# A change to a kernel

A Trainium2 kernel in Tile for eight cores. Each change is traced through the code before it is run; then its result is given, and at the end why.

## The inputs

From the reference program:

~~~python
kernel_name = 'mk_prb_d1_jaxref_r2_63489b'
~~~

The reference program's inputs, by name, type and shape, before any split over the cores:

~~~text
L0_attn_x: bfloat16 [8, 1024, 512]
L0_attn_W_in: bfloat16 [512, 2048]
L0_attn_conv_w: bfloat16 [1024, 1, 4]
L0_attn_conv_b: bfloat16 [1024]
L0_attn_W_x: bfloat16 [1024, 33]
L0_attn_A_log: bfloat16 [1024, 16]
L0_attn_D_param: bfloat16 [1024]
L0_attn_dt_bias: bfloat16 [1024]
L0_attn_W_out: bfloat16 [1024, 512]
L0_ffn_w_gate: bfloat16 [1408, 512]
L0_ffn_w_up: bfloat16 [1408, 512]
L0_ffn_w_down: bfloat16 [512, 1408]
~~~

## The kernel

This version passes the check below. Parts that the changes do not touch are left out, as marked.

~~~python
import bisect
import numpy as np
import concourse.bass as bass
from concourse import mybir
from concourse.libnrt import (
    PhysicalAddress,
    get_dma_mask_from_physical,
    logical_to_physical_core_id,
)
dt = mybir.dt
BF, F32, I32, U16 = dt.bfloat16, dt.float32, dt.int32, dt.uint16
AF = mybir.ActivationFunctionType
ALU = mybir.AluOpType
AX = mybir.AxisListType
GROUPS = [list(range(8))]
# ... lines 16 to 25 left out
def kernel(tc, ins, outs):
    nc = tc.nc
    out = outs[0]
    T, DM, DI, NS, NI = 1024, 512, 1024, 16, 1408
    KD = DI // 128
    KM = DM // 128
    TT = T // 128
    CH = 512
    CHUNKS = [(0, 512), (512, 384), (896, 128)]
    SG = 4
    JB = 88
    x_d = ins["L0_attn_x"]
    cD = nc.dram_tensor("c_rows", [NS, T], BF)
    zD = nc.dram_tensor("z_rows", [128, KD, T], BF)
    xcD = nc.dram_tensor("xc_rows", [128, KD, T], BF)
    ident_d = nc.inline_tensor(np.eye(128, dtype=np.float32), name="ident_f32")
    v, act, pool_e, pe, sp = nc.vector, nc.scalar, nc.gpsimd, nc.tensor, nc.sync
    with (
        tc.sbuf_pool(name="const", bufs=1) as cp,
        tc.psum_pool(name="ps", bufs=1) as pp,
    ):
        def bank(tag, dtype=F32, shape=None):
            bufs = {"g": 3, "bu": 3, "y": 2}[tag]
            if shape is None:
                shape = [128, 512] if dtype == F32 else [128, 1024]
            return pp.tile(shape, dtype, tag=tag, bufs=bufs, name="ps_" + tag)
        rot = [0]
        def anybank(dtype=F32, shape=None):
            rot[0] += 1
            return bank(["bu", "y", "bu", "y", "bu"][rot[0] % 5], dtype, shape)
        ident = cp.tile([128, 128], BF, name="ident")
        pool_e.dma_start(out=ident[:], in_=ident_d[:])
        ident32 = cp.tile([128, 128], F32, name="ident32")
        sp.dma_start(out=ident32[:], in_=ident_d[:])
        alog = cp.tile([128, KD * NS], BF, name="alog")
        Aneg = cp.tile([128, KD * NS], F32, name="Aneg")
        cb_b = cp.tile([128, KD], BF, name="cb_b")
        cbias = cp.tile([128, KD], F32, name="cbias")
# ... lines 64 to 67 left out
        wx = cp.tile([128, KD, 33], BF, name="wx")
        diagD = cp.tile([128, KD, 128], BF, name="diagD")
        state = cp.tile([128, KD * NS], BF, name="state")
        xqT = cp.tile([128, KM, T], BF, name="xqT")
        dtt = cp.tile([128, KD, T], BF, name="dtt")
        uT = cp.tile([128, TT, DI], BF, name="uT")
        uTv = uT[:].rearrange("p t (k q) -> p t k q", k=KD)
        Bt = cp.tile([128, TT, NS], F32, name="Bt")
        mine = cp.tile([128, 2112], BF, name="mine", tag="mine")
        def make_diag_b(c0, n, g):
            d = cp.tile([128, CH // 128, SG, 128], BF, name="dB", bufs=NS // SG)
            for t in range(n // 128):
                if c0 == 0 and g >= 2:
                    pool_e.tensor_tensor(
                        d[:, t],
                        ident[:].unsqueeze(1).to_broadcast([128, SG, 128]),
                        Bt[:, t, g * SG : g * SG + SG].unsqueeze(2).to_broadcast([128, SG, 128]),
                        ALU.mult,
                    )
                    continue
                for s in range(SG):
                    scal = Bt[:, c0 // 128 + t, g * SG + s : g * SG + s + 1]
                    if c0 == 0:
                        v.tensor_scalar(d[:, t, s, :], ident[:], scal, None, ALU.mult)
                    else:
                        act.activation(d[:, t, s, :], ident[:], AF.Copy, scale=scal)
            return d
        def load_c(c0, n, g):
            b = cp.tile([128, SG, CH], BF, name="cB", bufs=NS // SG)
            sp.dma_start(out=b[:, :, 0:n], in_=cD[g * SG : g * SG + SG, c0 : c0 + n].partition_broadcast(128))
            return b
        front_pool = tc.sbuf_pool(name="front", bufs=1, side="right")
        fp = front_pool.__enter__()
        if True:
            early_pool = tc.sbuf_pool(name="early", bufs=1)
            ep = early_pool.__enter__()
            xin = ep.tile([128, TT, DM], BF, name="xin")
            for h in range(4):
                sp.dma_start(
                    out=xin[:, 2 * h : 2 * h + 2, :],
                    in_=x_d[0, 256 * h : 256 * h + 256, :].rearrange("(a p) f -> p a f", p=128),
# ... lines 109 to 114 stand in the diff
            sp.dma_start(out=db_b[:], in_=ins["L0_attn_dt_bias"].rearrange("(p k) -> p k", k=KD))
            sp.dma_start(out=dp_b[:], in_=ins["L0_attn_D_param"].rearrange("(p k) -> p k", k=KD))
            sp.dma_start(out=wx[:], in_=ins["L0_attn_W_x"].rearrange("(p k) s -> p k s", k=KD))
            wgu = ep.tile([88, 4, DM], BF, name="wgu")
            sp.dma_start(out=wgu[:, 0:2, :], in_=ins["L0_ffn_w_gate"].rearrange("(e p) f -> p e f", p=88))
# ... lines 120 to 136 stand in the diff
                v.bn_stats(stats[:, t, :], xin[:, t, :])
                v.bn_aggr(mv[:, t, :], stats[:, t, :])
            def ln_sqrt(hs):
                act.activation(rstd[:, hs], mv[:, hs, 1], AF.Sqrt, bias=eps[:])
            def ln_rec(hs):
# ... lines 142 to 148 stand in the diff
                for k in range(KM):
                    pe.transpose(tp[:, k, :], S["xnb", t][:, 128 * k : 128 * k + 128], ident[:])
                del S["xnb", t]
            def ln_ev(t):
                v.tensor_copy(xnT[:, :, 128 * t : 128 * t + 128], S.pop(("lt", t))[:])
            ev(0, v.memset, eps[:], 1e-5)
            for t in range(TT):
                ev(11 + 0.75 * t, ln_stats, t)
            for h in range(4):
                b = 11 + 1.5 * h
                hs = slice(2 * h, 2 * h + 2)
                ev(b + 1.6, ln_sqrt, hs)
                ev(b + 2.2, ln_rec, hs)
                for i in range(2):
                    ev(b + 2.6 + 0.6 * i, ln_norm, 2 * h + i)
                    ev(b + 3.4 + 0.6 * i, ln_tr, 2 * h + i)
                    ev(b + 4.0 + 0.6 * i, ln_ev, 2 * h + i)
            def small():
# ... lines 167 to 173 stand in the diff
                    cw_b[:, k].unsqueeze(2).to_broadcast([128, 4, 128]),
# ... lines 175 to 208 stand in the diff
                    ep.tile([128, 32], F32, name=tg + "q_r", bufs=2)[0:P, 0:nb],
                    ep.tile([128, 512], F32, name=tg + "q_v", bufs=nbuf)[0:P, 0 : nb * 16],
                    ep.tile([128, 512], F32, name=tg + "q_m", bufs=nbuf)[0:P, 0 : nb * 16],
                )
            t3 = lambda a: a.rearrange("p (b j) -> p b j", j=16)
            over = lambda a: a.unsqueeze(2).to_broadcast([a.shape[0], a.shape[1], 16])
            def q_scale(key, src):
                scale, rinv, va, ma = S[key]
                v.tensor_reduce(scale, t3(src), axis=AX.X, op=ALU.max, apply_absolute_value=True)
                v.tensor_scalar(scale, scale, 1.0 / 6.0, 1e-12, ALU.mult, ALU.max)
                v.reciprocal(rinv, scale)
                v.tensor_scalar(rinv, rinv, TIE, None, ALU.mult)
            def q_div(key, src, eng):
                scale, rinv, va, ma = S[key]
                eng.tensor_tensor(t3(va), t3(src), over(rinv), ALU.mult)
            def q_magic(key):
                scale, rinv, va, ma = S[key]
                v.tensor_scalar(ma.bitcast(I32), va.bitcast(I32), 0x7F800000, None, ALU.bitwise_and)
                v.tensor_scalar(ma, ma, 1.0, MAGIC, ALU.max, ALU.mult)
            def q_round(key, dst, eng):
                scale, rinv, va, ma = S.pop(key)
                eng.tensor_tensor(va, va, ma, ALU.add)
                eng.tensor_tensor(va, va, ma, ALU.subtract)
                eng.tensor_tensor(dst, t3(va), over(scale), ALU.mult)
            mgu = mine[:, 0:1408].rearrange("p (k m j b) -> p k m j b", k=KM, m=2, j=16)
            wdq = ep.tile([64, 16, JB], BF, name="wdq")
            def wq(i):
                src = wgu[:, i, :] if i < 4 else wd[:, 512 * (i - 4) : min(512 * (i - 3), NI)]
                P, nb = (88, 32) if i < 4 else (64, min(32, JB - 32 * (i - 4)))
                if i < 4:
                    S["wgq", i] = ep.tile([88, DM], BF, name="wgq", bufs=2)
# ... lines 240 to 249 left out
            def wq_tr(m):
                tp = S["wt", m] = bank("g", BF, [128, KM, 2, 88])
                for k in range(KM):
                    for e in range(2):
                        pe.transpose(tp[:, k, e, :], S["wgq", 2 * m + e][:, 128 * k : 128 * k + 128], ident[0:88, 0:88])
            def wq_ev(m):
                tp = S.pop(("wt", m))
                for k in range(KM):
                    v.tensor_copy(
                        mgu[:, k, m].rearrange("p j b -> p b j"),
                        tp[:, k].rearrange("p e q -> p (e q)").rearrange("p (b j) -> p b j", j=16),
                    )
            def wd_tr():
                tp = S["wdt"] = bank("g", BF, [128, 11, 64])
                wdqf = wdq[:].rearrange("p j b -> p (j b)")
                for q in range(11):
                    pe.transpose(tp[:, q, :], wdqf[:, 128 * q : 128 * q + 128], ident[0:64, 0:64])
            def wd_ev():
                v.tensor_copy(mine[:, 1408:2112].rearrange("p (q n) -> p q n", n=64), S.pop("wdt")[:])
# ... lines 269 to 276 left out
            def xq_in(t):
                xnf = S["xnf", t] = ep.tile([128, DM], F32, name="xnf", bufs=2)
                act.activation(xnf[:], xin[:, t, :], AF.Identity, scale=rstd[:, t : t + 1], bias=nmr[:, t : t + 1])
                q_tiles(("xq", t), 32, 128, "x", 2)
            def xq_round(t):
                S["xqd", t] = ep.tile([128, DM], BF, name="xq", bufs=2)
                q_round(("xq", t), t3(S["xqd", t][:]), pool_e)
            def xq_tr(t):
                tp = S["xt", t] = bank("g", BF, [128, KM, 128])
                for k in range(KM):
                    pe.transpose(tp[:, k, :], S["xqd", t][:, 128 * k : 128 * k + 128], ident[:])
                del S["xqd", t]
            def xq_ev(t):
                act.copy(xqT[:, :, 128 * t : 128 * t + 128], S.pop(("xt", t))[:])
            for t in range(TT):
                b = 23 + 6.0 * t
                key = ("xq", t)
                ev(b, xq_in, t)
                ev(b + 1.5, lambda t=t, key=key: q_scale(key, S["xnf", t][:]))
                ev(b + 3.2, lambda t=t, key=key: q_div(key, S.pop(("xnf", t))[:], pool_e))
                ev(b + 5.5, q_magic, key)
                ev(b + 7.5, xq_round, t)
# ... lines 299 to 379 stand in the diff
                    ident[:].unsqueeze(1).to_broadcast([128, KD, 128]),
# ... lines 381 to 405 stand in the diff
            SLOT_US = {512: 1.5, 384: 0.9, 256: 0.6, 128: 0.34}
            stime = [0.0]
            for ci, _, _, _ in slots:
                stime.append(stime[-1] + SLOT_US[CHUNKS[ci][1]])
            events = {}
            def at(slot, fn):
                events.setdefault(max(slot, 0), []).append(fn)
            def at_us(t, fn):
                at(min(bisect.bisect_left(stime, t), len(slots) + 40), fn)
            dBs = {(0, g): dB0[g] for g in range(NG)}
            cBs, dAs, bus, hhs, yps, xts, zts, ygs, obs = {}, {}, {}, {}, {}, {}, {}, {}, {}
            ffn_t = {}
            def ctx(ci):
                c0, n = CHUNKS[ci]
                return c0, n, slice(c0, c0 + n), n // 128, c0 // 128
            def do_exp(j):
                ci, k, g, si = slots[j]
                c0, n, cs, nt, T0 = ctx(ci)
                col = k * NS + g * SG + si
                x = int(ci > 0)
                dA = cp.tile([128, CH], BF, name="dA", bufs=LEXP + 1)
                act.activation(dA[:, 0 : n + x], dtt[:, k, c0 - x : c0 + n], AF.Exp, scale=Aneg[:, col : col + 1])
                dAs[j] = dA
            def lbu(j):
                return LBU + 2 if j >= NSL - PER + 30 else LBU
            def do_bu(j):
                ci, k, g, si = slots[j]
                c0, n, cs, nt, T0 = ctx(ci)
                x = int(ci > 0)
                bu = bank("bu" if lbu(j) == LBU or j % 5 < 3 else "g")
                if x:
                    col = k * NS + g * SG + si
                    pe.matmul(bu[:, 0:1], ident[:], state[:, col : col + 1], start=True, stop=True)
                for t in range(nt):
                    pe.matmul(bu[:, x + 128 * t : x + 128 * t + 128], uTv[:, T0 + t, k, :], dBs[ci, g][:, t, si, :], start=True, stop=True)
                bus[j] = bu
            def do_scan(j):
                ci, k, g, si = slots[j]
                c0, n, cs, nt, T0 = ctx(ci)
                x = int(ci > 0)
                if si == 0:
                    hhs[j // SG] = cp.tile([128, SG, CH], BF, name="hh", bufs=4)
                v.tensor_tensor_scan(
                    hhs[j // SG][:, si, 0 : n + x], dAs.pop(j)[:, 0 : n + x], bus.pop(j)[:, 0 : n + x],
                    0.0, ALU.mult, ALU.add,
                )
            def do_hc(G):
                ci, k, g, _ = slots[G * SG]
                c0, n, cs, nt, T0 = ctx(ci)
                x = int(ci > 0)
                hh = hhs[G][:, :, x : n + x]
                if ci + 1 < len(CHUNKS):
                    pool_e.tensor_copy(state[:, k * NS + g * SG : k * NS + g * SG + SG], hh[:, :, n - 1])
                final = G >= len(slots) // SG - 2
                (v if final else pool_e).tensor_tensor(hh, hh, cBs[ci, g][:, :, 0:n], ALU.mult)
            def do_yacc(G, si):
                ci, k, g, _ = slots[G * SG]
                c0, n, cs, nt, T0 = ctx(ci)
                if g == 0 and si == 0:
                    yps[ci, k] = bank("y")
                    pe.matmul(yps[ci, k][:, 0:n], diagD[:, k, :], xts.pop((ci, k))[:, 0:n], start=True, stop=False)
                pe.matmul(yps[ci, k][:, 0:n], ident[:], hhs[G][:, si, int(ci > 0) : n + int(ci > 0)], start=False, stop=(g == NG - 1 and si == SG - 1))
                if si == SG - 1:
                    hhs.pop(G)
# ... lines 470 to 483 stand in the diff
                sp.dma_start(out=xts[ci, k][:, 0:n], in_=xcD[:, k, cs])
            def do_load_z(ci, k):
                c0, n, cs, nt, T0 = ctx(ci)
                zts[ci, k] = cp.tile([128, CH], BF, name="ztl", bufs=2)
                sp.dma_start(out=zts[ci, k][:, 0:n], in_=zD[:, k, cs])
            def do_loads_all(ci):
                c0, n, cs, nt, T0 = ctx(ci)
                xa = mp.tile([128, KD, n], BF, name="xa", tag="hg", bufs=2)
                sp.dma_start(out=xa[:], in_=xcD[:, :, cs])
                za = mp.tile([128, KD, n], BF, name="za", tag="hu", bufs=2)
                sp.dma_start(out=za[:], in_=zD[:, :, cs])
                for k in range(KD):
                    xts[ci, k], zts[ci, k] = xa[:, k, :], za[:, k, :]
            def ffn_mm(t, u):
                jg, m = u // 2, u % 2
                if u == 0:
                    ffn_t[t] = {
                        "h0": mp.tile([128, NI], BF, name="hg", bufs=2),
                        "h1": mp.tile([128, NI], BF, name="hu", bufs=2),
                    }
                ps = bank("g")
                for k in range(KM):
                    pe.matmul(ps[:, 0:352], xqT[:, k, 128 * t : 128 * t + 128], ev_gu[:, k, m, 4 * jg : 4 * jg + 4], start=(k == 0), stop=(k == KM - 1))
                ffn_t[t]["ps", u] = ps
            def ffn_ev(t, u):
                jg, m = u // 2, u % 2
                act.copy(ffn_t[t][f"h{m}"][:, 352 * jg : 352 * jg + 352], ffn_t[t].pop(("ps", u))[:, 0:352])
            def ffn_silu(t):
                act.activation(ffn_t[t]["h0"][:], ffn_t[t]["h0"][:], AF.Silu)
            def ffn_q1(t):
                d = ffn_t[t]
                hb = d["hb"] = mp.tile([128, NI], BF, name="hb", bufs=1)
                v.tensor_tensor(hb[:], d["h0"][:], d["h1"][:], ALU.mult)
            def ffn_q2(t):
                d = ffn_t[t]
                ha = d["ha"] = d["h1"]
                m1 = d["m1"] = mp.tile([128, 704], BF, name="m1", bufs=1)
                v.tensor_scalar(ha[:].bitcast(U16), d["hb"][:].bitcast(U16), 0x7FFF, None, ALU.bitwise_and)
                v.tensor_tensor(m1[:], ha[:, 0:704], ha[:, 704:], ALU.max)
            def ffn_q3(t):
                d = ffn_t[t]
                m1 = d["m1"]
                m2 = mp.tile([128, 352], BF, name="m2", bufs=1)
# ... lines 527 to 529 left out
                sc = d["sc"] = mp.tile([128, JB], BF, name="sc", bufs=2)
                v.tensor_scalar(sc[:], m2[:, 0:88], 1.0 / 6.0, 1e-12, ALU.mult, ALU.max)
            j3 = lambda a: a.rearrange("p (j b) -> p j b", b=JB)
            def ffn_q5(t):
                d = ffn_t[t]
                rc = mp.tile([128, JB], BF, name="rc", bufs=1)
                with nc.allow_low_precision(reason="the bf16 reciprocal multiplies bf16 values"):
                    v.reciprocal(rc[:], d["sc"][:])
                hv = d["hv"] = mp.tile([128, NI], BF, name="hv", bufs=2)
                v.tensor_tensor(j3(hv[:]), j3(d["hb"][:]), rc[:].unsqueeze(1).to_broadcast([128, 16, JB]), ALU.mult)
            def ffn_q6(t):
                d = ffn_t[t]
                hm = d["hm"] = mp.tile([128, NI], BF, name="hm", bufs=1)
                v.tensor_scalar(hm[:].bitcast(U16), d["hv"][:].bitcast(U16), 0x7F80, None, ALU.bitwise_and)
                v.tensor_scalar(hm[:], hm[:], 1.0, 96.0, ALU.max, ALU.mult)
            def ffn_q7(t, op):
                d = ffn_t[t]
                pool_e.tensor_tensor(d["hv"][:], d["hv"][:], d["hm"][:], op)
            def ffn_q8(t):
                d = ffn_t[t]
                v.tensor_tensor(j3(d["hv"][:]), j3(d["hv"][:]), d["sc"][:].unsqueeze(1).to_broadcast([128, 16, JB]), ALU.mult)
            def ffn_tr(t, h):
                d = ffn_t[t]
                if h == 0:
                    d["hT"] = mp.tile([128, 11, 128], BF, name="hT", bufs=1)
                    d["xr"] = mp.tile([128, DM], BF, name="xr", bufs=1)
                    sp.dma_start(out=d["xr"][:], in_=x_d[0, 128 * t : 128 * t + 128, :])
                q0, q1 = ((0, 6), (6, 11))[h]
                tp = d["tp", h] = bank("g", BF, [128, 6, 128])
                for q in range(q0, q1):
                    pe.transpose(tp[:, q - q0, :], d["hv"][:, 128 * q : 128 * q + 128], ident[:])
            def ffn_trc(t, h):
                d = ffn_t[t]
                q0, q1 = ((0, 6), (6, 11))[h]
                act.copy(d["hT"][:, q0:q1, :], d.pop(("tp", h))[:, 0 : q1 - q0, :])
            def ffn_dn(t, i):
                d = ffn_t[t]
                if i == 0:
                    d["po"] = bank("g")
                for q in range(4 * i, min(4 * i + 4, 11)):
                    pe.matmul(d["po"][:], d["hT"][:, q, :], ev_d[:, q], start=(q == 0), stop=False)
                if i == 2:
# ... lines 572 to 584 stand in the diff
                act.copy(obs[ci][:, t, :], obs.pop((ci, t))[:])
            def deliver(ci):
                c0, n, cs, nt, T0 = ctx(ci)
                ob = obs[ci]
                gath = ap.tile([128, 8, CH // 128, DM], BF, name="gath", tag="big")
                with tc.collective(replica_groups=GROUPS, shared_outs=[gath[:]], sems=1, stream=f"out{ci}") as cc:
                    for arm in tc.SwitchCoreId([mybir.EngineType.Pool], n=128):
                        r = arm.logical % 8
                        root = logical_to_physical_core_id(arm.logical - r, arm.node_id_4)
                        rpa = PhysicalAddress.from_phys(root, node_id=arm.node_id_4)
                        if r:
                            cc.remote_dma(
                                gath[:, r, 0:nt], ob[:, 0:nt], remote_sem=cc.sems[0], pid=rpa.pnc, routing_id=rpa.rid,
                                dma_engine_mask=get_dma_mask_from_physical(int(arm) % 128, root),
                            )
                        else:
                            cc.wait_entry_barrier(synchronizes=[gath[:]])
                            m = 0
                            for q in range(1, 8):
                                qp = logical_to_physical_core_id(arm.logical + q, arm.node_id_4)
                                m += bin(get_dma_mask_from_physical(qp, root)).count("1")
                            cc.wait_inc(cc.sems[0], m, acquire=[gath[:]])
                pid = nc.sync.partition_id()
                o_v = out[:, cs, :].rearrange("r (t p) f -> r p t f", p=128)
# ... lines 609 to 614 stand in the diff
                G = j // SG
                if si == 0 and g == 0:
                    if ci < 2:
                        at(j - 18, lambda ci=ci, k=k: do_loads(ci, k))
                        at(j - 3, lambda ci=ci, k=k: do_load_z(ci, k))
                    elif k == 0:
                        at(PER + 60, lambda ci=ci: do_loads_all(ci))
                if k == 0 and si == 0:
                    if ci:
                        def mk(ci=ci, g=g):
                            c0, n = CHUNKS[ci]
                            dBs[ci, g] = make_diag_b(c0, n, g)
                        at(j - 16 + SG - LBU + 1, mk)
                    at(j - 16 + 8 if ci else 0, lambda ci=ci, g=g: cBs.__setitem__((ci, g), load_c(CHUNKS[ci][0], CHUNKS[ci][1], g)))
                if si == SG - 1:
                    at(j + 1, lambda G=G: do_hc(G))
# ... lines 631 to 638 stand in the diff
                    at_us(b + 2.4 * u, lambda t=t, u=u: ffn_mm(t, u))
                    at_us(b + 2.4 * u + 2.5, lambda t=t, u=u: ffn_ev(t, u))
                at_us(b + 24.5, lambda t=t: ffn_silu(t))
                for i, f in enumerate((ffn_q1, ffn_q2, ffn_q3, ffn_q5, ffn_q6)):
                    at_us(b + 30 + 1.5 * i, lambda t=t, f=f: f(t))
                at_us(b + 40, lambda t=t: ffn_q7(t, ALU.add))
                at_us(b + 46, lambda t=t: ffn_q7(t, ALU.subtract))
                at_us(b + 54, lambda t=t: ffn_q8(t))
                for h in range(2):
                    at_us(b + 57 + 1.5 * h, lambda t=t, h=h: ffn_tr(t, h))
                    at_us(b + 59 + 1.5 * h, lambda t=t, h=h: ffn_trc(t, h))
                for i in range(3):
                    at_us(b + 63 + 1.5 * i, lambda t=t, i=i: ffn_dn(t, i))
                at_us(b + 69, lambda t=t: ffn_out(t))
            for ci, (c0, n) in enumerate(CHUNKS):
                nt = n // 128
# ... lines 655 to 699 stand in the diff
                        for j in range(LEXP):
                            do_exp(j)
                        for j in range(LBU):
                            do_bu(j)
                    for j in range(j0, j1):
                        if j + LEXP < NSL:
                            do_exp(j + LEXP)
                        for i in range(j, min(j + 8, NSL)):
                            if i - lbu(i) == j:
                                do_bu(i)
                        if j < NSL:
# ... lines 711 to 724 stand in the diff
~~~

## The check

Each version is built for the chip and then run in the instruction-level simulator with its race detector on. The run must end, and the outputs must be finite and agree with the reference within bounds. A version can fail by a data race, a semaphore race, a deadlock, NaN or inf, wrong values, a read of memory that it has not written, or a refusal by the build. The simulator fills memory that was never written with NaN and refuses most reads of bytes that still belong to an earlier tile. Tile gives a tile its slot at its first write; tiles of one tag take their slots in the order in which the code first writes them, while other ready work may be reordered; a deadlock over slots is found when the kernel is built. The race detector takes semaphore waits and drains, with what follows from them, as order. Queue order serves between TensorE's matmuls and transposes, except in the row-tile case below; on another engine it does not order a compute instruction's write after an earlier compute instruction's read, whatever the distance. It also counts as data races, when nothing orders them, two engines on one PSUM bank and 32-partition quadrant, reads included; two matmuls from different row tiles of one tiling mode into one bank and quadrant; and two Pool instructions in which different Q7 cores both read or both write the same 16 partitions, the cores being counted from each operand's start partition. A wait on an engine's compute instruction covers its earlier compute instructions. Most reads of SBUF or PSUM bytes last written under another tensor's name are refused, padding included.

## Change 1, to the kernel above

~~~diff
--- before.py
+++ after.py
@@ -109,6 +109,7 @@
                 )
             win_d = ins["L0_attn_W_in"].rearrange("(k p) n -> p k n", p=128)
             winx = fp.tile([128, KM, DI], BF, name="win")
+            winz = fp.tile([128, KM, DI], BF, name="winz")
             sp.dma_start(out=winx[:], in_=win_d[:, :, 0:DI])
             sp.dma_start(out=cw_b[:], in_=ins["L0_attn_conv_w"].rearrange("(p k) o c -> p k (o c)", k=KD))
             sp.dma_start(out=cb_b[:], in_=ins["L0_attn_conv_b"].rearrange("(p k) -> p k", k=KD))
@@ -120,17 +121,26 @@
             sp.dma_start(out=wgu[:, 2:4, :], in_=ins["L0_ffn_w_up"].rearrange("(e p) f -> p e f", p=88))
             wd = ep.tile([64, NI], BF, name="wd")
             sp.dma_start(out=wd[:], in_=ins["L0_ffn_w_down"][:, :])
+            sp.dma_start(out=winz[:], in_=win_d[:, :, DI:])
             sp.dma_start(out=alog[:], in_=ins["L0_attn_A_log"].rearrange("(p k) s -> p (k s)", k=KD))
             plan = []
+            later = []
+            TS = 47.0
             def ev(t, fn, *args):
-                plan.append((t, len(plan), fn, args))
+                if t >= TS:
+                    later.append((int((t - TS) / 0.95), fn, args))
+                else:
+                    plan.append((t, len(plan), fn, args))
+            def sl(slot, fn, *args):
+                later.append((slot, fn, args))
             xnT = fp.tile([128, KM, T], BF, name="xnT")
             stats = fp.tile([128, TT, 6], F32, name="stats")
             mv = fp.tile([128, TT, 2], F32, name="mv")
             rstd = fp.tile([128, TT], F32, name="rstd")
             nmr = fp.tile([128, TT], F32, name="nmr")
             eps = fp.tile([128, 1], F32, name="eps")
-            xc = fp.tile([128, KD, T], BF, name="xc")
+            halo = fp.tile([128, KD, 4], BF, name="halo")
+            xcs = {}
             wxv = winx[:].rearrange("p m (q k) -> p m k q", k=KD)
             S = {}
             def ln_stats(t):
@@ -142,7 +152,7 @@
                 v.reciprocal(rstd[:, hs], rstd[:, hs])
                 v.scalar_tensor_tensor(nmr[:, hs], mv[:, hs, 0], -1.0, rstd[:, hs], ALU.mult, ALU.mult)
             def ln_norm(t):
-                xnb = S["xnb", t] = ep.tile([128, DM], BF, name="xnb", bufs=3)
+                xnb = S["xnb", t] = ep.tile([128, DM], BF, name="xnb", bufs=2)
                 act.activation(xnb[:], xin[:, t, :], AF.Identity, scale=rstd[:, t : t + 1], bias=nmr[:, t : t + 1])
             def ln_tr(t):
                 tp = S["lt", t] = bank("g", BF, [128, KM, 128])
@@ -167,7 +177,7 @@
                 v.tensor_copy(cbias[:], cb_b[:])
                 v.tensor_copy(dbias[:], db_b[:])
             def conv_w(k):
-                cwd = S["cwd", k] = ep.tile([128, 4, 128], BF, name="cwd", bufs=5)
+                cwd = S["cwd", k] = ep.tile([128, 4, 128], BF, name="cwd", bufs=8)
                 pool_e.tensor_tensor(
                     cwd[:],
                     ident[:].unsqueeze(1).to_broadcast([128, 4, 128]),
@@ -175,34 +185,46 @@
                     ALU.mult,
                 )
             def xb_mm(k, c):
-                ps = S["xb", k, c] = anybank()
+                if k == 0:
+                    xcs[c] = fp.tile([128, KD, 512], BF, name="xc", bufs=1)
+                ps = S["xb", k, c] = anybank() if c == 0 else bank("g")
                 for m in range(KM):
                     pe.matmul(ps[:], wxv[:, m, k, :], xnT[:, m, 512 * c : 512 * c + 512], start=(m == 0), stop=(m == KM - 1))
             def xb_ev(k, c):
+                xbp = S["xbp", k, c] = ep.tile([128, 516], BF, name="xbp", bufs=3)
+                if c:
+                    pool_e.tensor_copy(xbp[:, 0:4], halo[:, k, :])
+                else:
+                    v.memset(xbp[:, 0:4], 0.0)
+                act.copy(xbp[:, 4:516], S.pop(("xb", k, c))[:])
                 if c == 0:
-                    S["xbp", k] = ep.tile([128, T + 4], BF, name="xbp", bufs=3)
-                    v.memset(S["xbp", k][:, 0:4], 0.0)
-                act.copy(S["xbp", k][:, 4 + c * 512 : 516 + c * 512], S.pop(("xb", k, c))[:])
+                    pool_e.tensor_copy(halo[:, k, :], xbp[:, 512:516])
             def xb_conv(k, c):
-                ps2 = S["cv", k, c] = anybank()
-                xbp, cwd = S["xbp", k], S["cwd", k]
+                ps2 = S["cv", k, c] = anybank() if c == 0 else bank("g")
+                xbp, cwd = S.pop(("xbp", k, c)), S["cwd", k]
                 for j in range(4):
-                    pe.matmul(ps2[:], cwd[:, j, :], xbp[:, 1 + j + c * 512 : 513 + j + c * 512], start=(j == 0), stop=(j == 3))
+                    pe.matmul(ps2[:], cwd[:, j, :], xbp[:, 1 + j : 513 + j], start=(j == 0), stop=(j == 3))
                 if c:
-                    del S["xbp", k], S["cwd", k]
+                    del S["cwd", k]
             def xb_silu(k, c):
-                act.activation(xc[:, k, 512 * c : 512 * c + 512], S.pop(("cv", k, c))[:], AF.Silu, bias=cbias[:, k : k + 1])
+                act.activation(xcs[c][:, k, :], S.pop(("cv", k, c))[:], AF.Identity if c else AF.Silu, bias=cbias[:, k : k + 1])
+            def xb_silu1(h):
+                act.activation(xcs[1][:, 4 * h : 4 * h + 4, :], xcs[1][:, 4 * h : 4 * h + 4, :], AF.Silu)
             ev(19.0, small)
             X0 = 19.0
-            for i in range(2 * KD):
-                k, c = i // 2, i % 2
-                b = X0 + 2 * i
-                if c == 0:
-                    ev(14 + k if k < 5 else b - 11, conv_w, k)
-                ev(b, xb_mm, k, c)
-                ev(b + 1.2, xb_ev, k, c)
-                ev(b + 4.5, xb_conv, k, c)
-                ev(b + 5.7, xb_silu, k, c)
+            for k in range(KD):
+                b = X0 + 2 * k
+                ev(14 + k, conv_w, k)
+                ev(b, xb_mm, k, 0)
+                ev(b + 1.2, xb_ev, k, 0)
+                ev(b + 4.5, xb_conv, k, 0)
+                ev(b + 5.7, xb_silu, k, 0)
+                sl(9 + 2 * k, xb_mm, k, 1)
+                sl(10 + 2 * k, xb_ev, k, 1)
+                sl(12 + 2 * k, xb_conv, k, 1)
+                sl(13 + 2 * k, xb_silu, k, 1)
+            for h in range(2):
+                sl(28, xb_silu1, h)
             def q_tiles(key, nb, P, tg, nbuf):
                 S[key] = (
                     ep.tile([128, 32], F32, name=tg + "q_s", bufs=2)[0:P, 0:nb],
@@ -299,81 +321,83 @@
                 ev(b + 14.5, xq_tr, t)
                 ev(b + 16.5, xq_ev, t)
             def wx_dt(c):
-                ps = S["dt", c] = bank("y")
+                ps = S["dt", c] = bank("y" if c == 0 else "g")
                 for k in range(KD):
-                    pe.matmul(ps[:], wx[:, k, 32:33].to_broadcast([128, 128]), xc[:, k, 512 * c : 512 * c + 512], start=(k == 0), stop=(k == KD - 1))
+                    pe.matmul(ps[:], wx[:, k, 32:33].to_broadcast([128, 128]), xcs[c][:, k, :], start=(k == 0), stop=(k == KD - 1))
             def wx_b(c):
-                psb = S["b", c] = bank("bu")
+                psb = S["b", c] = bank("bu" if c == 0 else "g")
                 for t in range(4):
                     for k in range(KD):
-                        pe.matmul(psb[:, NS * t : NS * t + NS], xc[:, k, 512 * c + 128 * t : 512 * c + 128 * t + 128], wx[:, k, 0:NS], start=(k == 0), stop=(k == KD - 1))
+                        pe.matmul(psb[:, NS * t : NS * t + NS], xcs[c][:, k, 128 * t : 128 * t + 128], wx[:, k, 0:NS], start=(k == 0), stop=(k == KD - 1))
             def wx_bev(c):
                 act.copy(Bt[:, 4 * c : 4 * c + 4, :], S.pop(("b", c))[:, 0 : 4 * NS].rearrange("p (t s) -> p t s", s=NS))
             def wx_c(c):
-                psc = S["c", c] = bank("bu")
+                psc = S["c", c] = bank("bu" if c == 0 else "g")
                 for k in range(KD):
-                    pe.matmul(psc[0:NS, :], wx[:, k, NS : 2 * NS], xc[:, k, 512 * c : 512 * c + 512], start=(k == 0), stop=(k == KD - 1))
+                    pe.matmul(psc[0:NS, :], wx[:, k, NS : 2 * NS], xcs[c][:, k, :], start=(k == 0), stop=(k == KD - 1))
             def wx_cev(c):
                 crow = fp.tile([NS, 512], BF, name="crow", bufs=1)
                 act.copy(crow[:], S.pop(("c", c))[0:NS, :])
                 sp.dma_start(out=cD[:, 512 * c : 512 * c + 512], in_=crow[:])
-            def ld_winz():
-                S["winz"] = fp.tile([128, KM, DI], BF, name="win")
-                sp.dma_start(out=S["winz"][:], in_=win_d[:, :, DI:])
-            WX = X0 + 2 * 2 * KD + 5
-            ev(WX - 0.5, ld_winz)
-            for c in range(2):
-                b = WX + 2.2 * c
-                ev(b, wx_dt, c)
-            ev(WX + 4.4, wx_b, 0)
-            ev(WX + 6.6, wx_bev, 0)
-            ev(WX + 6.4, wx_c, 0)
-            ev(WX + 9, wx_cev, 0)
-            ZB = WX + 8.6
-            ev(ZB + 8.2, wx_b, 1)
-            ev(ZB + 11, wx_bev, 1)
-            ev(ZB + 10.5, wx_c, 1)
-            ev(ZB + 13, wx_cev, 1)
-            zs = S["zs"] = fp.tile([128, KD, 512], BF, name="zs", bufs=1)
-            wz = lambda m, k: S["winz"][:].rearrange("p m (q k) -> p m k q", k=KD)[:, m, k, :]
-            def zb_mm(k):
-                ps = S["z", k] = bank("bu")
+            WX = X0 + 2 * KD + 3.2
+            ev(WX, wx_dt, 0)
+            ev(WX + 2.1, wx_b, 0)
+            ev(WX + 3.6, wx_bev, 0)
+            ev(WX + 4.0, wx_c, 0)
+            ev(WX + 6.5, wx_cev, 0)
+            sl(30, wx_dt, 1)
+            sl(33, wx_b, 1)
+            sl(35, wx_bev, 1)
+            sl(35, wx_c, 1)
+            sl(38, wx_cev, 1)
+            wz = lambda m, k: winz[:].rearrange("p m (q k) -> p m k q", k=KD)[:, m, k, :]
+            def z_mm(k, c):
+                ps = S["z", k] = bank("g")
                 for m in range(KM):
-                    pe.matmul(ps[:], wz(m, k), xnT[:, m, 0:512], start=(m == 0), stop=(m == KM - 1))
-            def zb_silu(k):
-                act.activation(zs[:, k, :], S.pop(("z", k))[:], AF.Silu)
-                if k % 4 == 3:
-                    sp.dma_start(out=zD[:, k - 3 : k + 1, 0:512], in_=zs[:, k - 3 : k + 1, :])
-            for k in range(KD):
-                ev(ZB + k, zb_mm, k)
-                ev(ZB + k + 1.2, zb_silu, k)
+                    pe.matmul(ps[:], wz(m, k), xnT[:, m, 512 * c : 512 * c + 512], start=(m == 0), stop=(m == KM - 1))
+            def z_ev(k, c):
+                if k == 0:
+                    S["zs", c] = fp.tile([128, KD, 512], BF, name="zs", bufs=1)
+                act.copy(S["zs", c][:, k, :], S.pop(("z", k))[:])
+            def z_silu(h, c):
+                hs = slice(4 * h, 4 * h + 4)
+                act.activation(S["zs", c][:, hs, :], S["zs", c][:, hs, :], AF.Silu)
+                sp.dma_start(out=zD[:, hs, 512 * c : 512 * c + 512], in_=S["zs", c][:, hs, :])
+            for c, s0 in ((0, 0), (1, 29)):
+                for k in range(KD):
+                    sl(s0 + k, z_mm, k, c)
+                    sl(s0 + k + 2, z_ev, k, c)
+                for h in range(2):
+                    sl(s0 + 11, z_silu, h, c)
             def sp_xc(c):
-                sp.dma_start(out=xcD[:, :, 512 * c : 512 * c + 512], in_=xc[:, :, 512 * c : 512 * c + 512])
+                sp.dma_start(out=xcD[:, :, 512 * c : 512 * c + 512], in_=xcs[c][:])
             def soft(c, k):
                 act.activation(dtt[:, k, 512 * c : 512 * c + 512], S["dt", c][:], AF.Softplus, bias=dbias[:, k : k + 1])
             def u_mul(c, k):
                 u = S["u", c, k] = fp.tile([128, 512], BF, name="u", bufs=2)
-                v.tensor_tensor(u[:], dtt[:, k, 512 * c : 512 * c + 512], xc[:, k, 512 * c : 512 * c + 512], ALU.mult)
+                v.tensor_tensor(u[:], dtt[:, k, 512 * c : 512 * c + 512], xcs[c][:, k, :], ALU.mult)
             def u_tr(c, k):
                 u = S.pop(("u", c, k))
-                tp = S["ut", c, k] = bank("bu", BF, [128, 4, 128])
+                tp = S["ut", c, k] = bank("bu" if c == 0 else "g", BF, [128, 4, 128])
                 for t in range(4):
                     pe.transpose(tp[:, t, :], u[:, 128 * t : 128 * t + 128], ident[:])
             def u_ev(c, k):
                 v.tensor_copy(uTv[:, c * 4 : c * 4 + 4, k, :], S.pop(("ut", c, k))[:])
-            SB = ZB + 9.4
-            for c in range(2):
-                for k in range(KD):
-                    b = SB + 0.6 * k + 5.0 * c
-                    ev(b, soft, c, k)
-                    ev(b + 0.9, u_mul, c, k)
-                    ev(b + 1.6, u_tr, c, k)
-                    ev(b + 2.4, u_ev, c, k)
-                ev(SB + 5 + c, sp_xc, c)
+            SB = WX + 2.4
+            for k in range(KD):
+                b = SB + 0.6 * k
+                for o, f in ((0, soft), (0.9, u_mul), (1.6, u_tr), (2.4, u_ev)):
+                    plan.append((b + o, len(plan), f, (0, k)))
+                sl(41, soft, 1, k)
+                sl(42 + k // 2, u_mul, 1, k)
+                sl(42 + k // 2, u_tr, 1, k)
+                sl(43 + k // 2, u_ev, 1, k)
+            ev(TS, sp_xc, 0)
+            sl(44, sp_xc, 1)
             def a_exp():
                 act.activation(Aneg[:], alog[:], AF.Exp)
                 v.tensor_scalar(Aneg[:], Aneg[:], -1.0, None, ALU.mult)
-            ev(SB + 10.2, a_exp)
+            plan.append((TS + 1, len(plan), a_exp, ()))
             def diag_d():
                 pool_e.tensor_tensor(
                     diagD[:],
@@ -381,25 +405,15 @@
                     dp_b[:].unsqueeze(2).to_broadcast([128, KD, 128]),
                     ALU.mult,
                 )
-            ev(70, diag_d)
+            ev(23, diag_d)
             dB0 = {}
             for g in range(NS // SG):
-                ev(WX + 9.5 + 3.0 * g, lambda g=g: dB0.__setitem__(g, make_diag_b(0, CHUNKS[0][1], g)))
+                ev(WX + 4.5 + g, lambda g=g: dB0.__setitem__(g, make_diag_b(0, CHUNKS[0][1], g)))
             ET = mybir.EngineType
             with tc.manual_schedule(engines={ET.PE, ET.Activation, ET.DVE, ET.Pool}):
                 for _, _, fn, args in sorted(plan, key=lambda e: e[:2]):
                     fn(*args)
-            early_pool.__exit__(None, None, None)
-            main_pool = tc.sbuf_pool(name="main", bufs=1, reuse_waits="tile")
-            ap = main_pool.__enter__()
-            every = ap.tile([128, 8, 2112], BF, name="every", tag="big")
-            with tc.collective(replica_groups=GROUPS, shared_outs=[every[:]], sems=1) as cc:
-                cc.remote_dma_broadcast_einops(every[:], mine[:], remote_sem=cc.sems[0], repeat="R p f -> S p R f")
-                cc.wait_inc(cc.sems[0], 16, acquire=[every[:]])
-            ev_gu = every[:, :, 0:1408].rearrange("p r (k m j b) -> p k m j r b", k=KM, m=2, j=16)
-            ev_d = every[:, :, 1408:2112].rearrange("p r (q n) -> p q r n", n=64)
-            ffnx = ap.tile([128, TT, DM], F32, name="ffnx")
-            pools = [None]
+            pools = [None, None]
             NG = NS // SG
             slots = [(ci, k, g, si) for ci in range(len(CHUNKS)) for k in range(KD) for g in range(NG) for si in range(SG)]
             PER = KD * NS
@@ -470,14 +484,14 @@
             def do_yg(ci, k):
                 c0, n, cs, nt, T0 = ctx(ci)
                 if k == 0:
-                    pool, tag = ((pools[0], "ygA"), (ap, "ygB"))[ci % 2]
-                    ygs[ci] = pool.tile([128, KD, n], BF, name=f"yg{ci}", tag=tag, bufs=1)
+                    tag = ("ygA", "ygB")[ci % 2]
+                    ygs[ci] = pools[1].tile([128, KD, n], BF, name=f"yg{ci}", tag=tag, bufs=1)
                 yg, yp, zt = ygs[ci][:, k, 0:n], yps.pop((ci, k))[:, 0:n], zts.pop((ci, k))[:, 0:n]
-                if ci == 0 or k == KD - 1:
+                if ci != 1 or k == KD - 1:
                     v.tensor_tensor(yg, yp, zt, ALU.mult)
                 else:
                     act.copy(yg, yp)
-                    v.tensor_tensor(yg, yg, zt, ALU.mult)
+                    at(16 * KD * ci + 16 * k + 32, lambda: v.tensor_tensor(yg, yg, zt, ALU.mult))
             def do_loads(ci, k):
                 c0, n, cs, nt, T0 = ctx(ci)
                 xts[ci, k] = cp.tile([128, CH], BF, name="xtl", bufs=2)
@@ -572,13 +586,13 @@
                     pe.matmul(d["po"][:], ident[:], d["xr"][:], start=False, stop=True)
             def ffn_out(t):
                 act.copy(ffnx[:, t, :], ffn_t.pop(t)["po"][:])
-            def wo_mm(ci, t, k0, k1):
-                po = obs.get((ci, t))
-                if po is None:
-                    po = obs[ci, t] = bank("g")
-                    pe.matmul(po[:], ident32[:], ffnx[:, ctx(ci)[4] + t, :], start=True, stop=False)
-                for k in range(k0, k1):
-                    pe.matmul(po[:], ygs[ci][:, k, 128 * t : 128 * t + 128], wout[:, k, :], start=False, stop=(k == KD - 1))
+            def wo_start(ci, t, q):
+                if q == 0:
+                    obs[ci, t] = bank("g")
+                qs = slice(128 * q, 128 * q + 128)
+                pe.matmul(obs[ci, t][:, qs], ident32[:], ffnx[:, ctx(ci)[4] + t, qs], start=True, stop=False)
+            def wo_mm(ci, t, k):
+                pe.matmul(obs[ci, t][:], ygs[ci][:, k, 128 * t : 128 * t + 128], wout[:, k, :], start=False, stop=(k == KD - 1))
             def wo_add(ci, t):
                 if t == 0:
                     obs[ci] = cp.tile([128, CH // 128, DM], BF, name="ob", tag="mine")
@@ -609,6 +623,7 @@
                 sp.dma_start(out=o_v[0], in_=ob[:, 0:nt])
                 for r in range(1, 8):
                     sp.dma_start(out=o_v[r], in_=gath[:, r, 0:nt], cond=(pid < 1))
+            PH1, PH2 = 38, 48
             NSL = len(slots)
             LEXP, LBU = 6, 2
             for j, (ci, k, g, si) in enumerate(slots):
@@ -631,8 +646,8 @@
                     for i in range(SG):
                         at(j + SG + 4 + i, lambda G=G, i=i: do_yacc(G, i))
                     if g == NG - 1:
-                        at(j + 2 * SG + 5, lambda ci=ci, k=k: do_yg(ci, k))
-            t0, PT = 20.0, 20.0
+                        at(max(j + 2 * SG + 5, PH1), lambda ci=ci, k=k: do_yg(ci, k))
+            t0, PT, WO1 = 72.0, 18.0, 100
             for t in range(TT):
                 b = t0 + PT * t
                 for u in range(8):
@@ -655,45 +670,31 @@
                 if ci == 0:
                     j0 = PER + 2 * SG + 6
                     for t in range(nt):
-                        for k in range(-1, KD):
-                            at(j0 + 8 * t + max(k, 0), lambda ci=ci, t=t, k=k: wo_mm(ci, t, max(k, 0), k + 1))
+                        for q in range(4):
+                            at(j0 + 8 * t + q, lambda ci=ci, t=t, q=q: wo_start(ci, t, q))
+                        for k in range(KD):
+                            at(j0 + 8 * t + 3 + (k + 1) // 2, lambda ci=ci, t=t, k=k: wo_mm(ci, t, k))
                         at(j0 + 8 * t + 10, lambda ci=ci, t=t: wo_add(ci, t))
                     j1 = j0 + 8 * nt + 6
                     at_us(max(stime[j1], t0 + PT * 7 + 73), lambda ci=ci: deliver(ci))
-                elif ci + 1 < len(CHUNKS):
+                else:
+                    js = ci * PER + (WO1 if ci == 1 else 24)
+                    for t in range(nt):
+                        for q in range(4):
+                            at(js + 4 * t + q, lambda ci=ci, t=t, q=q: wo_start(ci, t, q))
+                    js += 4 * nt
                     for k in range(KD):
                         for t in range(nt):
-                            jj = max(ci * PER + 50 + nt * k + t, ci * PER + 16 * k + 15 + 2 * SG + 11 + t)
-                            at(jj, lambda ci=ci, t=t, k=k: wo_mm(ci, t, k, k + 1))
+                            jj = max(js + nt * k + t, ci * PER + 16 * k + 15 + 2 * SG + 11 + t)
+                            at(jj, lambda ci=ci, t=t, k=k: wo_mm(ci, t, k))
                     for t in range(nt):
-                        at(jj + 4 + t, lambda ci=ci, t=t: wo_add(ci, t))
+                        at(jj + (4 if ci == 1 else 0) + t, lambda ci=ci, t=t: wo_add(ci, t))
                     at(jj + 6 + nt, lambda ci=ci: deliver(ci))
-                else:
-                    for k in range(KD):
-                        jj = ci * PER + 16 * k + 15 + 2 * SG + 8
-                        for t in range(nt):
-                            at(jj, lambda ci=ci, t=t, k=k: wo_mm(ci, t, k, k + 1))
-                    for t in range(nt):
-                        at(NSL + 40 + t, lambda ci=ci, t=t: wo_add(ci, t))
-                    at(NSL + 50, lambda ci=ci: deliver(ci))
-            def z_mm(k):
-                ps = zps[k] = bank("g")
-                for m in range(KM):
-                    pe.matmul(ps[:], wz(m, k), xnT[:, m, 512:1024], start=(m == 0), stop=(m == KM - 1))
-            def z_ev(k):
-                if k == 0:
-                    zps["t"] = fp.tile([128, KD, 512], BF, name="zs", bufs=1)
-                act.copy(zps["t"][:, k, :], zps.pop(k)[:])
-            def z_silu(h):
-                hs = slice(4 * h, 4 * h + 4)
-                act.activation(zps["t"][:, hs, :], zps["t"][:, hs, :], AF.Silu)
-                sp.dma_start(out=zD[:, hs, 512:1024], in_=zps["t"][:, hs, :])
-            zps = {}
-            for k in range(KD):
-                at(k + 1, lambda k=k: z_mm(k))
-                at(k + 3, lambda k=k: z_ev(k))
-            for h in range(2):
-                at(4 * h + 7, lambda h=h: z_silu(h))
+            early_events = {}
+            for slot, fn, args in later:
+                early_events.setdefault(slot, []).append(lambda fn=fn, args=args: fn(*args))
+            for slot, fns in early_events.items():
+                events[slot] = fns + events.get(slot, [])
             def run(j0, j1):
                 with tc.manual_schedule(engines={ET.PE, ET.Activation, ET.DVE, ET.Pool}):
                     if j0 == 0:
@@ -711,14 +712,24 @@
                             do_scan(j)
                         for fn in events.pop(j, ()):
                             fn()
-            PH1 = 13
             run(0, PH1)
+            early_pool.__exit__(None, None, None)
+            main_pool = tc.sbuf_pool(name="main", bufs=1, reuse_waits="tile")
+            ap = pools[1] = main_pool.__enter__()
+            every = ap.tile([128, 8, 2112], BF, name="every", tag="big")
+            with tc.collective(replica_groups=GROUPS, shared_outs=[every[:]], sems=1) as cc:
+                cc.remote_dma_broadcast_einops(every[:], mine[:], remote_sem=cc.sems[0], repeat="R p f -> S p R f")
+                cc.wait_inc(cc.sems[0], 16, acquire=[every[:]])
+            ev_gu = every[:, :, 0:1408].rearrange("p r (k m j b) -> p k m j r b", k=KM, m=2, j=16)
+            ev_d = every[:, :, 1408:2112].rearrange("p r (q n) -> p q r n", n=64)
+            run(PH1, PH2)
             front_pool.__exit__(None, None, None)
             mid_pool = tc.sbuf_pool(name="mid", bufs=1, side="right", reuse_waits="tile")
             mp = mid_pool.__enter__()
             pools[0] = mp
+            ffnx = mp.tile([128, TT, DM], F32, name="ffnx")
             wout = mp.tile([128, KD, DM], BF, name="wout")
             sp.dma_start(out=wout[:], in_=ins["L0_attn_W_out"].rearrange("(p k) n -> p k n", k=KD))
-            run(PH1, max(NSL, max(events) + 1))
+            run(PH2, max(NSL, max(events) + 1))
             mid_pool.__exit__(None, None, None)
             main_pool.__exit__(None, None, None)
~~~

### Trace

1. The diff, hunk by hunk.
   - `winz` becomes its own `fp` tile, loaded early on `sp`.
   - `ev` sends times from `TS = 47.0` on to `later`; `sl` adds slot entries; `halo` and `xcs` replace `xc`.
   - `xnb` goes to 2 bufs and `cwd` to 8.
   - `xb_*`: half 0 stays in the plan, half 1 moves to slots 9 to 28 with `g` banks.
   - `wx_*`, `z_*`, `soft`, `u_*`, `sp_xc`: half 1, and all of z, move to slots. `zb_mm`, `zb_silu` and `ld_winz` are removed.
   - The `early`/`main` pool switch moves to slot `PH1 = 38`, the `front`/`mid` switch to `PH2 = 48`; `ffnx` moves to `mp`.
   - `do_yg` is held to slot 38 or later, and its multiply for chunk 1 is deferred.
   - `wo_start` preloads the residual in 128-column quarters; `wo_mm`, `t0`, `PT` and the delivery slots change.
   - `later` is merged into `events`, ahead of the existing entries of each slot.

2. `xc` with one buffer: does half 1 overwrite half 0 too soon? `xcs[1]` is first written by `xb_silu(0, 1)` at slot 13. The readers of `xcs[0]` are `wx_dt`, `wx_b`, `wx_c` (38.2 to 42.2), `u_mul(0, k)` (up to 40.6 + 4.2 + 0.9 = 45.7) and `sp_xc(0)`. The last has `ev(TS, ...)`, so it goes to slot 0. All come before slot 13, and Tile makes the new tile's first write wait for their release. Closed.

3. `halo`: who writes it before `xb_ev(k, 1)` reads it? `pool_e.tensor_copy(halo[:, k, :], xbp[:, 512:516])` runs in the plan for every k, the last at 33 + 1.2 = 34.2. The first read is at slot 10. In `xbp`, columns 4 to 515 hold 512 tokens, so columns 512 to 515 are the last four of half 0. The taps `1 + j : 513 + j` reach column 515 at j = 3. Closed.

4. `g` banks, three slots: can slots 29 to 41 deadlock? `wx_dt(1)` holds one from 30 until `soft(1, 7)` at 41. At slot 33 z tiles 2 and 3 and dt are held when `wx_b(1)` wants a fourth. `z_ev(2)` on ScalarE frees it and needs only `z_mm(2)`, earlier on TensorE. Next, `z_mm(4)` waits for `z_ev(3)`, `xq_tr(7)` at 34 for `wx_bev(1)`, and `wx_c(1)` at 35 for `xq_ev(7)` at 36. Each release rests on TensorE work already issued, and the `do_exp` and scan in between need `bu` tiles issued two slots ahead. The printed lines show no cycle. The times of the weight transposes are left out, so their share stays open.

5. `wo_start` starts four groups in one bank, one `start=True` per 128-column quarter. Does a later start spoil an earlier quarter? The Trainium skill's PSUM page says that `first_mm` clears the bits of the whole bank on the written quadrants but not the data. A later matmul without it overwrites where the bit is clear. After quarter q = 3, the bits of quarters 0 to 2 are therefore clear again, unless another write sets them. The first `wo_mm(ci, t, 0)` would then overwrite the residual of columns 0 to 383 and add only in the last quarter. On a chip this would be a fault of values, late in the run.

6. cD and xcD: is each row written before it is loaded? `wx_cev(0)` is at 38.2 + 6.5 = 44.7, in the plan. `load_c` for chunk 0 is at slot 0, after the plan. `do_loads(0, 0)` is at `max(0 - 18, 0)` = slot 0 and reads `xcD[:, 0, 0:512]`. `sp_xc(0)` is also in slot 0, but `events[slot] = fns + events.get(slot, [])` puts it in front. Closed.

7. zD gets the same question. The old `zb_silu` stored half 0 at the end of the plan, before slot 0; it is gone. The only writer now is `z_silu(h, c)`, with `sl(s0 + 11, z_silu, h, c)`. Half 0 is stored at slot 11 and half 1 at slot 40. The reader for chunks 0 and 1 is unchanged: `at(j - 3, lambda ci=ci, k=k: do_load_z(ci, k))`.
   - k = 0: j = 0, slot `max(-3, 0)` = 0.
   - k = 1: j = 16, slot 13, after 11.
   - k = 7: j = 112, slot 109.
   - Chunk 1, k = 0: j = 128, slot 125, after 40.

   So only `do_load_z(0, 0)` is early. At slot 0 it issues `sp.dma_start(out=zts[ci, k][:, 0:n], in_=zD[:, k, cs])` for `zD[:, 0, 0:512]`, eleven slots before any store to those bytes.

8. Can anything put the store first? The merge orders entries inside one slot only, and `run` pops slot 0 before slot 11. Tile takes dependencies from the order in which the code issues accesses, so the load is the earlier access and the store at slot 11 has to wait for it. `zD` is a plain `nc.dram_tensor` with no initial contents, and no printed line writes it earlier. The load therefore takes bytes never written.

9. What follows from those bytes? `do_yg(0, 0)` at slot 38 takes `zts.pop((0, 0))` and, for chunk 0, runs `v.tensor_tensor(yg, yp, zt, ALU.mult)`. The fill is NaN, so `yg` for k = 0 would be NaN and reach `wo_mm` for every row of chunk 0.

10. The remaining places, briefly. `do_yg` at slot 38 runs in `run(PH1, PH2)`, after `pools[1]` is set. The printed uses of `ep` tiles in slots end at `xq_ev(7)` in slot 36. The uses of `fp` tiles end at `u_ev(1, 7)` in slot 46, below 48. `ffnx` in `mp` is first written after 72 us, later than slot 48 at 1.5 us a slot (72 us), where the event falls in the last phase. The space totals cannot be formed from the printed lines.

11. Weighing. The early load of `zD[:, 0, 0:512]` is certain on every schedule and is met at slot 0. The bank starts of step 5 come later, after chunk 0's scans. The forecast is a read of DRAM that was never written; the same fault could instead be reported as the NaN which it carries into `yg`.

Verdict before the run: it reads memory that it has not written, or goes out of bounds (chance of passing: 4 in 100).

### Result

The version produced NaN or inf.

~~~text
concourse.bass_interp.WorkerFailure: Worker process crashed during simulation: 1 (exit code 1), 2 (exit code 1), 3 (exit code 1), 4 (exit code 1), 5 (exit code 1), 6 (exit code 1), 7 (exit code 1), 8 (exit code 1)
Worker 1 raised bass_rust.NonfiniteError: z_rows has 65536 nan elements, 100%
(The other workers' errors are in this exception's `raised`, and on stderr.)
~~~

## Trying a fix

Step 7 found it: the 65536 NaN elements of `z_rows` are 128 x 512, `zD[:, 0, 0:512]`, loaded at slot 0. Only that load must follow slot 11; `do_yg` waits until 38. Step 5's bank clearing is mended too: only quarter 0 may start.

~~~diff
--- before.py
+++ after.py
@@ -591,5 +591,5 @@
                     obs[ci, t] = bank("g")
                 qs = slice(128 * q, 128 * q + 128)
-                pe.matmul(obs[ci, t][:, qs], ident32[:], ffnx[:, ctx(ci)[4] + t, qs], start=True, stop=False)
+                pe.matmul(obs[ci, t][:, qs], ident32[:], ffnx[:, ctx(ci)[4] + t, qs], start=(q == 0), stop=False)
             def wo_mm(ci, t, k):
                 pe.matmul(obs[ci, t][:], ygs[ci][:, k, 128 * t : 128 * t + 128], wout[:, k, :], start=False, stop=(k == KD - 1))
@@ -632,5 +632,5 @@
                     if ci < 2:
                         at(j - 18, lambda ci=ci, k=k: do_loads(ci, k))
-                        at(j - 3, lambda ci=ci, k=k: do_load_z(ci, k))
+                        at(max(j - 3, 12), lambda ci=ci, k=k: do_load_z(ci, k))
                     elif k == 0:
                         at(PER + 60, lambda ci=ci: do_loads_all(ci))
~~~

Slot 12 follows the store of slot 11, and the other loads keep their slots and the tag's order. The two `ztl` buffers still suffice: row 2 waits for `do_yg(0, 0)`, as before. Quarter 0 clears the bank, so the other quarters overwrite and later products add. The risk is a race or a wrong value in the rewritten second half that the crash at slot 0 hid; the printed slots show none. Chance of passing: 82 in 100.

The patched version read memory that it had not written, or went out of bounds.

~~~text
concourse.bass_interp.WorkerFailure: Worker process crashed during simulation: 1 (exit code 1), 2 (exit code 1), 3 (exit code 1), 4 (exit code 1), 5 (exit code 1), 6 (exit code 1), 7 (exit code 1), 8 (exit code 1)
Worker 1 raised RuntimeError: Attempt to read data for sbuf tensor xc_258 (id: 54) accessed memory that's uninitialized
(The other workers' errors are in this exception's `raised`, and on stderr.)
~~~

### A second try, on top of the first

The `z_rows` fault is gone and another one that it hid now shows: uninitialized bytes of an `xc` tile are read. With `X0 = 19.0` and `KD = 8`, `xb_silu(7, 0)` runs at 33 + 5.7 = 38.7. The change set `WX = X0 + 2 * KD + 3.2`, so `ev(WX, wx_dt, 0)` stands at 38.2 and multiplies all eight rows of `xcs[0]`, row 7 included, before that row is written. The plan is issued in sorted order, so nothing puts the write first; step 2 checked only the overwrite. `wx_b` at 40.3, `wx_c` at 42.2 and `u_mul` from 41.5 come after 38.7, and in half 1 the last write, at slot 28, precedes `wx_dt` at 30. A repair must put only `wx_dt(0)` behind 38.7 and before `soft` at 40.6; moving `WX` would shift every later step as well.

~~~diff
--- before.py
+++ after.py
@@ -341,5 +341,5 @@
                 sp.dma_start(out=cD[:, 512 * c : 512 * c + 512], in_=crow[:])
             WX = X0 + 2 * KD + 3.2
-            ev(WX, wx_dt, 0)
+            ev(WX + 0.6, wx_dt, 0)
             ev(WX + 2.1, wx_b, 0)
             ev(WX + 3.6, wx_bev, 0)
~~~

At 38.8 the projection follows the activation of row 7 at 38.7 and still precedes `soft(0, 0)` at 40.6. Its `y` bank is requested after every printed `anybank` call, as before, so no slot order changes and no space is added. Early loads such as `z_rows` show nothing of later phases, so a race or wrong value in the second half may still be hidden; the printed read and write times show none. Chance of passing: 82 in 100.

The patched version passed the check.

The run confirms both moves and the written order behind them; it was not run on a chip. The patch cures the faults and adds no further order; the quarter starts were not tested alone. "every later step": slot entries and `a_exp` do not depend on `WX`. Raising `WX` instead would also put the read behind the write. "Only that load must follow": rows 1 to 7 must too, and did.

## Why change 1 failed

The rule in both faults is that a read must stand after its write in the code, from which Tile takes the order; it comes from the code and the stated check. Before the change, `zb_silu` stored half 0 of z inside the plan, and `WX = X0 + 2 * 2 * KD + 5` put `wx_dt` at 56, behind the last activation at 54.7.

On a chip, not run, the harm would be real: the load would take whatever the DRAM held, and `v.tensor_tensor(yg, yp, zt, ALU.mult)` would gate chunk 0's k = 0 with it. In the same way `wx_dt(0)` would sum whatever row 7 of the tile held.

The trace in hindsight. The forecast had the right cause, but the recorded class is NaN or inf, which step 11 allowed, and not the unwritten read that the verdict named. The NaN was reported in `z_rows` itself and not, as step 11 had it, in `yg`. Steps 7 and 8 decided it.

Step 4, "`do_exp` and scan in between need `bu` tiles": `do_exp` uses none, reading `dtt` and `Aneg` and writing `dA`; only the scan reads `bu`. Step 10, "uses of `fp` tiles end at `u_ev(1, 7)` in slot 46": `u_ev` touches PSUM and `uT`, a `cp` tile; the last printed use is `u_tr(1, 7)` at slot 45. Its `ep` claim errs the same way: `xq_ev(7)` reads PSUM and writes `xqT`, a `cp` tile, so the last printed `ep` use is `xq_tr(7)` at slot 34.

Step 2 listed the readers of `xcs[0]` from 38.2 on but did not set them against its last write; the second run showed that miss. Step 5's second fault was met by no run: the first try had already put `start=(q == 0)` in, which clears the bits once, and the patched version passed with it. Step 4's doubt over left-out weight transposes is settled for the patched version, which was built and ran to the end.

To carry over. When a producer or its readers are moved in a schedule, compute the time or slot of every store and of every load, clamped early loads and the last row of a tile included, for DRAM scratch tensors and on-chip tiles alike, and check that each read's code comes after its write.
